# A change to a kernel

A Trainium2 kernel in raw Bass. Each change is traced through the code before it is run; then its result is given, and at the end why.

## The inputs

From the reference program:

~~~python
kernel_name = 'mk_decoder_postln_d1_seqx_r8_b4d205'
~~~

The reference program's inputs, by name, type and shape:

~~~text
x: float32 [32, 64, 128]
ctx_1024: float32 [32, 64, 128]
L0_attn_Wqkv: float32 [384, 128]
L0_attn_Wout: float32 [128, 128]
L0_xattn_Wq: float32 [128, 128]
L0_xattn_bq: float32 [128]
L0_xattn_Wk: float32 [128, 128]
L0_xattn_bk: float32 [128]
L0_xattn_Wv: float32 [128, 128]
L0_xattn_bv: float32 [128]
L0_xattn_Wo: float32 [128, 128]
L0_xattn_bo: float32 [128]
L0_ffn_Wr: float32 [128, 8]
L0_ffn_W1: float32 [8, 128, 512]
L0_ffn_b1: float32 [8, 512]
L0_ffn_W2: float32 [8, 512, 128]
L0_ffn_b2: float32 [8, 128]
~~~

## The kernel

This version passes the check below. Parts that the changes do not touch are left out, as marked.

~~~python
from contextlib import ExitStack
import concourse.bass as bass
from concourse import mybir
import numpy as np
F32 = mybir.dt.float32
ALU = mybir.AluOpType
ACT = mybir.ActivationFunctionType
AX = mybir.AxisListType
P = 128
BATCH, SEQ, D = 32, 64, 128
PAIRS = BATCH // 2
HEADS, DH = 16, 8
# ... lines 13 to 16 left out
E = 8
FF = 512
FJ = FF // P
TOPK = 2
CAP = int(SEQ / E * 1.25)
PSLOT = 2 * CAP
ESLOT = PAIRS * PSLOT
DSLOT = E * PSLOT
BSLOT = E * CAP
A, B = 0, 1
def need(eng, sem, count):
    if isinstance(count, int) and count <= 0:
        return
    eng.wait_ge(sem, count)
def capped(n):
    return min(n, PAIRS) if isinstance(n, int) else n
def peeled(eng, count, body, first=1):
    for m in range(first):
        body(m)
    with eng.Fori(first, count) as m:
        body(m)
# ... lines 38 to 47 left out
def decoder_kernel(nc, t_in, out):
    with ExitStack() as ctx:
        def sb(name, shape):
            return ctx.enter_context(nc.sbuf_tensor(name, shape, F32))
        def sem(name):
            return ctx.enter_context(nc.semaphore(name))
        def sem2(name):
            return [sem(name + "_self"), sem(name + "_cross")]
        xT = sb("xT", [P, PAIRS * P])
        cT = sb("cT", [P, PAIRS * P])
        xnat = sb("xnat", [P, PAIRS, D])
        x1b_all = sb("x1b_all", [P, PAIRS, D])
        x2_all = sb("x2_all", [P, PAIRS, D])
        logits = sb("logits", [P, PAIRS, E])
        ident = sb("ident", [P, P])
        hmask = sb("hmask", [P, 4, SEQ])
        before = sb("before", [P, P])
        rank = sb("rank", [P, E])
        slotno = sb("slotno", [P, PSLOT])
        wq = [sb("wq_self", [P, D]), sb("wq_cross", [P, D])]
        wk = [sb("wk_self", [P, D]), sb("wk_cross", [P, D])]
        wv = [sb("wv_self", [P, D]), sb("wv_cross", [P, D])]
        wo = [sb("wo_self", [P, D]), sb("wo_cross", [P, D])]
        ones_sel = sb("ones_sel", [P, 2, 32])
        bias = sb("bias", [P, 4])
        bo_row = sb("bo_row", [1, D])
        ones_row = sb("ones_row", [1, P])
        bv_cols = sb("bv_cols", [P, P])
        bo_all = sb("bo_all", [P, D])
        wr = sb("wr", [P, E])
        b1 = sb("b1", [P, E, FJ])
        b2 = sb("b2", [P, E])
# ... lines 80 to 82 left out
        QZ = [sb(f"QZ{n}", [P, 2, 4, SEQ]) for n in (A, B)]
        KM = [sb(f"KM{n}", [P, 2, 4, SEQ]) for n in (A, B)]
        VB = [sb(f"VB{n}", [P, 8, 96]) for n in (A, B)]
        MX = [sb(f"MX{n}", [P, 2, 8]) for n in (A, B)]
        PZ = [sb(f"PZ{n}", [P, 2, 8, SEQ]) for n in (A, B)]
# ... lines 88 to 91 left out
        R = [sb(f"R{n}", [P, D]) for n in (A, B)]
# ... lines 93 to 96 left out
        XN = [sb(f"XN{n}", [P, D]) for n in (A, B)]
        x2T = sb("x2T", [P, P])
        rmax = sb("rmax", [P, PAIRS])
        rz = sb("rz", [P, PAIRS, E])
        prob = sb("prob", [P, PAIRS, E])
        pick = [sb(f"pick{k}", [P, PAIRS, E]) for k in range(TOPK)]
        cand = sb("cand", [P, PAIRS, E])
# ... lines 104 to 118 stand in the diff
        S_bank = [bank[0], bank[1]]
        PT_bank = [bank[2], bank[3]]
        QV_bank = bank[4]
        K_bank = bank[5]
# ... lines 123 to 129 stand in the diff
        qv_done, k_done = sem2("qv_done"), sem2("k_done")
        qz_ready, vb_ready, km_ready = sem2("qz_ready"), sem2("vb_ready"), sem2("km_ready")
        s_done, mx_ready, z_ready, p_ready = sem2("s_done"), sem2("mx_ready"), sem2("z_ready"), sem2("p_ready")
        clip_go, clip_ready = [sem("clip_go0"), sem("clip_go1")], sem("clip_ready")
        t_done, pt_ready, pv_done = sem2("t_done"), sem2("pt_ready"), sem2("pv_done")
        den_ready, rec_ready, on_ready, y_done = sem("den_ready"), sem2("rec_ready"), sem2("on_ready"), sem2("y_done")
        r_ready, st_ready, mv_ready, ve_ready = sem2("r_ready"), sem2("st_ready"), sem2("mv_ready"), sem2("ve_ready")
        rs_ready, xn_ready, xt_done, xt_ready = sem2("rs_ready"), sem2("xn_ready"), sem2("xt_done"), sem2("xt_ready")
        x1b_ready, x2_kept, lg_done, lg_ready = sem("x1b_ready"), sem("x2_kept"), sem("lg_done"), sem("lg_ready")
# ... lines 139 to 158 stand in the diff
            def load(dst, name, s, view=None):
                src = t_in[name] if view is None else view
                sp.dma_start(dst, src).then_inc(s, 16)
                return 1
            half = PAIRS * P // 8
            n = load(xT[:, 0:half], "xT", first_in, t_in["xT"][:, 0:half])
            n += load(wq[A][:], "wq_self", first_in) + load(wk[A][:], "wk_self", first_in)
            n += load(wv[A][:], "wv_self", first_in) + load(hmask[:], "hmask", first_in)
            n += load(ident[:], "ident", first_in)
            assert n == FIRST
            n = load(wo[A][:], "wo_self", rest_in) + load(ones_sel[:], "ones_sel", rest_in) + load(xnat[:], "xnat", rest_in)
            n += load(xT[:, half:], "xT", rest_in, t_in["xT"][:, half:])
            n += load(cT[:], "cT", rest_in)
            for dst, name in ((wq[B], "wq_cross"), (wk[B], "wk_cross"), (wv[B], "wv_cross"), (wo[B], "wo_cross"),
                              (bias, "bias"), (bo_row, "bo_row"), (wr, "wr"), (b1, "b1"),
# ... lines 174 to 188 stand in the diff
                    sp.dma_start(out[bass.ds(2 * m + k, 1)].rearrange("o t c -> t (o c)"), res[k][:]).then_inc(out_done, 16)
            sp.wait_ge(out_done, 16 * PAIRS)
        @block.gpsimd
        def _(pool):
            for n in (A, B):
                nc.gpsimd.memset(QZ[n][:], 0.0)
                nc.gpsimd.memset(VB[n][:], 0.0)
# ... lines 196 to 203 stand in the diff
                nc.gpsimd.tensor_copy(xs[n][:], src.unsqueeze(2).broadcast_to([P, 2, 2, SEQ])).then_inc(xs_ready[n], 1)
            def power(n, u):
                need(pool, ve_ready[n], u + 1)
                nc.gpsimd.tensor_tensor(RS[n][:], VE[n][:], mhalf[:], ALU.pow).then_inc(rs_ready[n], 1)
            def clip(u, b):
                pool.wait_ge(zero_ready, 1)
# ... lines 210 to 212 left out
            def keep_x1(u):
                need(pool, xn_ready[A], u + 1)
                if isinstance(u, int):
                    pool.wait_ge(bo_ready, 1)
                nc.gpsimd.tensor_tensor(x1b_all[:, bass.ds(u, 1)].rearrange("p o c -> p (o c)"), XN[A][:],
                                        bo_all[:], ALU.add).then_inc(x1b_ready, 1)
            def keep_x2(u):
                need(pool, xn_ready[B], u + 1)
# ... lines 221 to 226 stand in the diff
                if u1 is not None:
                    clip(u1, 0)
                    clip(u1, 1)
                if u3 is not None:
                    power(B, u3)
                if u0 is not None:
                    stage(A, u0)
                if u3 is not None:
                    keep_x2(u3)
# ... lines 236 to 274 stand in the diff
                need(act, qv_done[n], u + 1)
                need(act, s_done[n], 2 * u)
                for g in range(4):
                    r = slice(32 * g, 32 * g + 32)
                    src = QV_bank[r, 0:P].rearrange("p (b q) -> p b q", b=2)
                    if n == A:
                        last = nc.scalar.activation(QZ[n][r, :, g], src, ACT.Copy)
                    else:
                        last = nc.scalar.activation(QZ[n][r, :, g], src, ACT.Identity, bias=bias[r, 0:1])
                last.then_inc(qz_ready[n], 1)
            def spread_values(n, u):
                need(act, pv_done[n], 2 * u)
                src = QV_bank[:, P:3 * P].rearrange("p (m g h d) -> p m g h d", g=2, h=2, d=DH)
                dst = VB[n][:].rearrange("p m (h j) -> p m h j", h=2)
                for hl in range(2):
                    r = slice(64 * hl, 64 * hl + 64)
                    last = nc.scalar.activation(dst[r, :, :, DH * hl:DH * hl + DH], src[r, :, :, hl], ACT.Copy)
                last.then_inc(vb_ready[n], 1)
# ... lines 293 to 296 left out
            def turned_probs(n, u, b):
                need(act, t_done[n], 2 * u + b + 1)
                need(act, pv_done[n], 2 * u + b - 1)
                nc.scalar.activation(PT[n][:, b].rearrange("p m q -> p (m q)"), PT_bank[n][:], ACT.Copy)\
                    .then_inc(pt_ready[n], 1)
            def turned_x(n, u):
                need(act, xt_done[n], u + 1)
                if n == A:
                    need(act, qv_done[B], u)
                    nc.scalar.activation(x1T[:].rearrange("p b q -> p (b q)"), Y_bank[:, P:2 * P], ACT.Copy)\
                        .then_inc(xt_ready[n], 1)
                else:
                    need(act, lg_done, u)
# ... lines 310 to 319 stand in the diff
                    exponentials(A, u1, 0)
                if u2 is not None:
# ... lines 322 to 327 stand in the diff
                if u1 is not None:
                    turned_probs(A, u1, 0)
                if u2 is not None:
# ... lines 331 to 357 stand in the diff
                    act.wait_ge(ye_done[k], m)
                nc.scalar.activation(HT[k][:, j], bank[j][:, 0:ESLOT], ACT.Relu,
                                     bias=b1[:, bass.ds(e, 1), j]).then_inc(h_ready_act, 1)
            def experts(m):
                for k in range(2):
                    e = 2 * m + k
                    for j in (0, 2):
                        hidden(e, k, j, m)
# ... lines 366 to 372 stand in the diff
                experts(m)
            def keep_turned(m):
                for k in range(2):
                    act.wait_ge(ygt_done[k], m + 1)
                    need(act, c_done[k], m)
                    nc.scalar.activation(yg[k][0:BSLOT].rearrange("p n c -> p (n c)"), bank[k][0:BSLOT, :], ACT.Copy)\
                        .then_inc(yg_ready[k], 1)
            peeled(act, PAIRS // 2, keep_turned)
        @block.tensor
        def _(pe):
            mm = nc.tensor.matmul
            def project(n, u):
                need(pe, xs_ready[n], u + 1)
                def bank_read(ready):
                    need(pe, ready[A], u if n == A else capped(u + 2))
                    need(pe, ready[B], u - 1 if n == A else u)
# ... lines 389 to 394 stand in the diff
                last.then_inc(qv_done[n], 1)
                bank_read(km_ready)
                mm(K_bank[:, 0:P], wk[n][:], xs[n][:, :, 0], start=True, stop=True).then_inc(k_done[n], 1)
            def scores(n, u, b):
                need(pe, qz_ready[n], u + 1)
                need(pe, km_ready[n], u + 1)
                need(pe, z_ready[n], 2 * u + b)
                for gp in range(2):
                    last = mm(S_bank[n][:, 256 * gp:256 * gp + 256], QZ[n][:, b, 2 * gp:2 * gp + 2], KM[n][:, b],
                              start=True, stop=True)
                last.then_inc(s_done[n], 1)
            def turn_probs(n, u, b):
                need(pe, clip_ready if n == A else p_ready[B], 2 * u + b + 1)
                need(pe, pt_ready[n], 2 * u + b)
                for m in range(4):
                    last = nc.tensor.transpose(PT_bank[n][:, P * m:P * m + P], PZ[n][:, b, 2 * m:2 * m + 2].rearrange("p h k -> p (h k)"), ident[:])
                last.then_inc(t_done[n], 1)
            def weigh_values(n, u, b):
                need(pe, pt_ready[n], 2 * u + b + 1)
                need(pe, vb_ready[n], u + 1)
                need(pe, on_ready[A], u if n == A else capped(u + 2))
                need(pe, on_ready[B], u - 1 if n == A else u)
                for col, sums in ((0, False), (P, True)):
                    for hp in range(2):
                        for g in range(4):
                            w = ones_sel[:, hp] if sums else VB[n][:, 4 * b + g, 32 * hp:32 * hp + 32]
                            q = SEQ * (g % 2)
                            last = mm(O_bank[32 * g:32 * g + 32, col + SEQ * b:col + SEQ * b + SEQ], w,
                                      PT[n][:, b, 2 * (g // 2) + hp, q:q + SEQ], start=(hp == 0), stop=(hp == 1))
# ... lines 424 to 555 stand in the diff
            def mask_keys(n, u):
                need(dve, k_done[n], u + 1)
                need(dve, s_done[n], 2 * u)
                src = K_bank[:, 0:P].rearrange("p (b k) -> p b k", b=2)
                if n == A:
                    V.tensor_tensor(KM[n][:], src.unsqueeze(2).broadcast_to([P, 2, 4, SEQ]), headed(hmask[:], 2), ALU.mult)\
                        .then_inc(km_ready[n], 1)
                else:
                    for b in range(2):
                        last = V.scalar_tensor_tensor(KM[n][:, b], headed(src[:, b], 4), bias[:, 1:2], hmask[:],
                                                      ALU.add, ALU.mult)
                    last.then_inc(km_ready[n], 1)
            def row_max(n, u, b):
                need(dve, s_done[n], 2 * u + b + 1)
                V.tensor_reduce(MX[n][:, b], S_bank[n][:].rearrange("p (h k) -> p h k", k=SEQ), AX.X, ALU.max)\
                    .then_inc(mx_ready[n], 1)
            def less_max(n, u, b):
                need(dve, mx_ready[n], 2 * u + b + 1)
                need(dve, t_done[n], 2 * u + b - 1)
                V.tensor_tensor(PZ[n][:, b], S_bank[n][:].rearrange("p (h k) -> p h k", k=SEQ),
                                MX[n][:, b].unsqueeze(2).broadcast_to([P, 8, SEQ]), ALU.subtract).then_inc(z_ready[n], 1)
            def normalise(n, u):
                need(dve, pv_done[n], 2 * u + 2)
                den = O_bank[:, P:2 * P]
                if n == A:
                    V.tensor_scalar(DEN[:], den, SOFTMAX_EPS, None, ALU.add).then_inc(den_ready, 1)
                    need(dve, den_ready, u + 1)
                    den = DEN[:]
                V.reciprocal(REC[n][:], den).then_inc(rec_ready[n], 1)
                need(dve, rec_ready[n], u + 1)
                need(dve, y_done[n], u)
                V.tensor_tensor(ON[n][:], O_bank[:, 0:P], REC[n][:], ALU.mult).then_inc(on_ready[n], 1)
            def residual(n, u):
                need(dve, y_done[n], u + 1)
                if n == A:
                    x = xnat[:, bass.ds(u, 1)]
                else:
                    need(dve, x1b_ready, u + 1)
                    x = x1b_all[:, bass.ds(u, 1)]
                V.tensor_tensor(R[n][:], Y_bank[:, 0:D], x.rearrange("p o c -> p (o c)"), ALU.add).then_inc(r_ready[n], 1)
                need(dve, r_ready[n], u + 1)
                V.bn_stats(ST[n][:], R[n][:]).then_inc(st_ready[n], 1)
                dve.wait_ge(rest_in, 16 * REST)
                need(dve, st_ready[n], u + 1)
                V.bn_aggr(MV[n][:], ST[n][:]).then_inc(mv_ready[n], 1)
                need(dve, mv_ready[n], u + 1)
                V.tensor_scalar(VE[n][:], MV[n][:, 1:2], LN_EPS, None, ALU.add).then_inc(ve_ready[n], 1)
            def layer_norm(n, u):
                need(dve, rs_ready[n], u + 1)
                need(dve, xt_done[n], u)
                need(dve, x1b_ready if n == A else x2_kept, u)
# ... lines 607 to 637 stand in the diff
                    mask_keys(A, u0)
                if u1 is not None:
                    residual(A, u1)
            pipeline(dve, iteration)
# ... lines 642 to 646 left out
            wide = lambda t: t[:].unsqueeze(2).broadcast_to([P, PAIRS, E])
            dve.wait_ge(lg_ready, PAIRS)
            then(V.tensor_reduce(rmax[:], logits[:], AX.X, ALU.max))
            V.tensor_tensor(rz[:], logits[:], wide(rmax), ALU.subtract).then_inc(rz_ready, 1)
            dve.wait_ge(rexp_ready, 1)
            then(V.tensor_reduce(rmax[:], prob[:], AX.X, ALU.add))
            then(V.reciprocal(rmax[:], rmax[:]))
            then(V.tensor_tensor(prob[:], prob[:], wide(rmax), ALU.mult))
            left = prob
            for k in range(TOPK):
                then(V.tensor_reduce(rmax[:], left[:], AX.X, ALU.max))
                then(V.tensor_tensor(cand[:], left[:], wide(rmax), ALU.is_equal))
                then(V.tensor_tensor(cand[:], cand[:], headed(rank[:], PAIRS), ALU.mult))
                then(V.tensor_reduce(rmax[:], cand[:], AX.X, ALU.max))
                then(V.tensor_tensor(pick[k][:], cand[:], wide(rmax), ALU.is_equal))
                if k == 0:
                    flat = lambda t: t[:].rearrange("p u e -> p (u e)")
                    then(V.scalar_tensor_tensor(flat(rz), flat(pick[0]), -2.0, flat(prob), ALU.mult, ALU.add))
# ... lines 665 to 684 stand in the diff
                    for j in (1, 3):
                        dve.wait_ge(h_done, FJ * e + j + 1)
                        if not isinstance(m, int) or m > 0:
                            dve.wait_ge(ye_done[k], m)
                        V.tensor_scalar(HT[k][:, j], bank[j][:, 0:ESLOT], b1[:, bass.ds(e, 1), j], 0.0, ALU.add, ALU.max)\
                            .then_inc(h_ready_dve, 1)
                    if k == 0 and (not isinstance(m, int) or m > 0):
# ... lines 692 to 698 stand in the diff
                experts(m)
            odd_result(E // 2 - 1)
            def sum_stats(k, m):
                dve.wait_ge(c_done[k], m + 1)
                need(dve, res_ready[k], m)
                V.tensor_tensor(R[k][:], bank[6 + k][:, 0:D], x2_all[:, bass.ds(2 * m + k, 1)].rearrange("p o c -> p (o c)"),
                                ALU.add).then_inc(fr_ready[k], 1)
                dve.wait_ge(fr_ready[k], m + 1)
                V.bn_stats(ST[k][:], R[k][:]).then_inc(fst[k], 1)
                dve.wait_ge(rest_in, 16 * REST)
                dve.wait_ge(fst[k], m + 1)
                V.bn_aggr(MV[k][:], ST[k][:]).then_inc(fmv[k], 1)
                dve.wait_ge(fmv[k], m + 1)
                V.tensor_scalar(VE[k][:], MV[k][:, 1:2], LN_EPS, None, ALU.add).then_inc(fve[k], 1)
            def finish(m):
                for k in range(2):
                    sum_stats(k, m)
                for k in range(2):
                    dve.wait_ge(frs[k], m + 1)
                    need(dve, out_done, 32 * m)
                    V.tensor_scalar(res[k][:], R[k][:], MV[k][:, 0:1], RS[k][:], ALU.subtract, ALU.mult)\
                        .then_inc(res_ready[k], 1)
            peeled(dve, PAIRS // 2, finish)
FIRST = 6
REST = 17
def kernel(x, ctx_1024, L0_attn_Wqkv, L0_attn_Wout, L0_xattn_Wq, L0_xattn_bq, L0_xattn_Wk, L0_xattn_bk, L0_xattn_Wv,
# ... lines 725 to 734 left out
    slot = np.where(batch[:, None, None] == np.arange(2)[None, :, None], np.arange(CAP)[None, None, :], -2)
    arrays = {
        "xT": c(x.reshape(PAIRS * P, D).T),
        "cT": c(ctx_1024.reshape(PAIRS * P, D).T),
        "xnat": c(x.reshape(PAIRS, P, D).transpose(1, 0, 2)),
        "wq_self": c(wqkv[:, 0:D]), "wk_self": c(wqkv[:, D:2 * D]), "wv_self": c(wqkv[:, 2 * D:3 * D]),
# ... lines 741 to 743 left out
        "bias": c(np.stack([np.asarray(b) for b in (L0_xattn_bq, L0_xattn_bk, L0_xattn_bv, L0_xattn_bo)], axis=1)),
        "bo_row": c(np.asarray(L0_xattn_bo)[None, :]),
        "wr": c(np.asarray(L0_ffn_Wr)),
        "w1": c(np.asarray(L0_ffn_W1)), "w2": c(np.asarray(L0_ffn_W2)),
        "b1": c(np.asarray(L0_ffn_b1).reshape(E, FJ, P).transpose(2, 0, 1)),
        "b2": c(np.asarray(L0_ffn_b2).T),
        "ident": np.eye(P, dtype=f),
        "hmask": c(np.broadcast_to((hh[:, None, None] == np.arange(4)[None, :, None]), (P, 4, SEQ)).astype(f)),
        "ones_sel": c(np.broadcast_to((np.arange(4)[None, None, :, None] == 2 * np.arange(2)[None, :, None, None]
                                       + batch[:, None, None, None]), (P, 2, 4, DH)).reshape(P, 2, 32).astype(f)),
        "before": ((tok[:, None] < tok[None, :]) & (batch[:, None] == batch[None, :])).astype(f),
        "rank": c(np.broadcast_to(E - np.arange(E), (P, E)).astype(f)),
# ... lines 756 to 758 left out
    t_in = {k: nc.dram_tensor(f"in_{k}", v.shape, F32, kind="ExternalInput").ap() for k, v in arrays.items()}
# ... lines 760 to 763 left out
~~~

## The check

Each version is built for the chip and then run in the instruction-level simulator with its race detector on. The run must end, and the outputs must be finite and agree with the reference within bounds. A version can fail by a data race, a semaphore race, a deadlock, NaN or inf, wrong values, a read of memory that it has not written, or a refusal by the build. The simulator fills memory that was never written with NaN and refuses most reads of bytes that still belong to an earlier tile. The race detector takes semaphore waits and drains, with what follows from them, as order. Queue order serves between TensorE's matmuls and transposes, except in the row-tile case below; on another engine it does not order a compute instruction's write after an earlier compute instruction's read, whatever the distance. It also counts as data races, when nothing orders them, two engines on one PSUM bank and 32-partition quadrant, reads included; two matmuls from different row tiles of one tiling mode into one bank and quadrant; and two Pool instructions in which different Q7 cores both read or both write the same 16 partitions, the cores being counted from each operand's start partition. A wait on an engine's compute instruction covers its earlier compute instructions. Most reads of SBUF or PSUM bytes last written under another tensor's name are refused, padding included.

## Change 1, to the kernel above

~~~diff
--- before.py
+++ after.py
@@ -104,15 +104,13 @@
         chosen = sb("chosen", [P, PAIRS, E])
         gate = sb("gate", [P, PAIRS, E])
         place = sb("place", [P, PAIRS, E])
-        disp = sb("disp", [P, PAIRS, E, PSLOT])
-        gdisp = sb("gdisp", [P, PAIRS, E, PSLOT])
-        x2s = [sb(f"x2s{n}", [P, D]) for n in range(2)]
+        disp = sb("disp", [P, PAIRS, 2, E, CAP])
+        gdisp = sb("gdisp", [P, PAIRS, 2, E, CAP])
         buf = sb("buf", [P, E, ESLOT])
-        yexp = sb("yexp", [P, E, ESLOT])
-        w1 = [sb(f"w1_{n}", [P, FF]) for n in range(2)]
-        w2 = [sb(f"w2_{n}", [P, FJ, D]) for n in range(2)]
+        yexp = sb("yexp", [P, 2 * PAIRS, E, CAP])
+        w1 = sb("w1", [P, E, FF])
+        w2 = sb("w2", [P, E, FJ, D])
         HT = [sb(f"HT{n}", [P, FJ, ESLOT]) for n in range(2)]
-        yg_in = [sb(f"yg_in{n}", [P, 4, BSLOT]) for n in range(2)]
         yg = [sb(f"yg{n}", [P, 4, P]) for n in range(2)]
         res = [sb(f"res{n}", [P, D]) for n in range(2)]
         bank = [ctx.enter_context(nc.psum_tensor(f"bank{n}", [P, 512], F32)) for n in range(8)]
@@ -123,7 +121,7 @@
         O_bank = bank[6]
         Y_bank = bank[7]
         first_in, rest_in, out_done = sem("first_in"), sem("rest_in"), sem("out_done")
-        w_in = [sem("w_in0"), sem("w_in1")]
+        w_in = sem("w_in")
         zero_ready, bv_ready = sem("zero_ready"), sem("bv_ready")
         bo_sum, bo_ready = sem("bo_sum"), sem("bo_ready")
         xs_ready = sem2("xs_ready")
@@ -139,20 +137,30 @@
         ye_done = [sem("ye_done0"), sem("ye_done1")]
         h_done, h_ready_act, h_ready_dve = sem("h_done"), sem("h_ready_act"), sem("h_ready_dve")
         y_ready = [sem("yexp_ready0"), sem("yexp_ready1")]
-        x2s_ready = [sem("x2s_ready0"), sem("x2s_ready1")]
         d_done = [sem("d_done0"), sem("d_done1")]
         buf_ready = [sem("buf_ready0"), sem("buf_ready1")]
-        ygin_ready = [sem("ygin_ready0"), sem("ygin_ready1")]
         ygt_done = [sem("ygt_done0"), sem("ygt_done1")]
         yg_ready = [sem("yg_ready0"), sem("yg_ready1")]
         c_done = [sem("c_done0"), sem("c_done1")]
         fr_ready, fst, fmv = [sem("fr0"), sem("fr1")], [sem("fst0"), sem("fst1")], [sem("fmv0"), sem("fmv1")]
         fve, frs, res_ready = [sem("fve0"), sem("fve1")], [sem("frs0"), sem("frs1")], [sem("res0"), sem("res1")]
         router, rz_ready, rexp_ready = sem("router"), sem("rz_ready"), sem("rexp_ready")
-        chosen_ready, pos_done, disp_ready, gdisp_ready = sem("chosen_ready"), sem("pos_done"), sem("disp_ready"), sem("gdisp_ready")
+        chosen_ready, pos_done, gate_ready, disp_ready, gdisp_ready = sem("chosen_ready"), sem("pos_done"), sem("gate_ready"), sem("disp_ready"), sem("gdisp_ready")
         def headed(ap, n):
             return ap.unsqueeze(1).broadcast_to([ap.shape[0], n, *ap.shape[1:]])
         xt_view = [t[:, :].rearrange("p (u b k) -> p u b k", b=2, k=SEQ) for t in (xT, cT)]
+        def by_slot(t):
+            return t[:].unsqueeze(3).broadcast_to([P, PAIRS, E, CAP])
+        def slots_of(u):
+            v = buf[:].rearrange("p e (u b s) -> p u e b s", b=2, s=CAP)
+            return v[:, bass.ds(u, 1)].rearrange("p o e b s -> p (o e) b s")
+        def dispatched(ps):
+            return ps[:, 0:DSLOT].rearrange("p (b e s) -> p e b s", b=2, s=CAP)
+        def expert_result(e):
+            v = yexp[:].rearrange("p n e s -> p e n s")
+            return v[:, bass.ds(e, 1)].rearrange("p o n s -> p (o n) s")
+        def result(ps):
+            return ps[:, 0:ESLOT].rearrange("p (n s) -> p n s", s=CAP)
         block = ctx.enter_context(nc.Block())
         @block.sync
         def _(sp):
@@ -174,15 +182,8 @@
                               (b2, "b2"), (before, "before"), (rank, "rank"), (slotno, "slotno")):
                 n += load(dst[:], name, rest_in)
             assert n == REST
-            def weights(e, k):
-                sp.dma_start(w1[k][:], t_in["w1"][bass.ds(e, 1)].rearrange("o c f -> c (o f)")).then_inc(w_in[k], 16)
-                sp.dma_start(w2[k][:], t_in["w2"][bass.ds(e, 1)].rearrange("o (j p) c -> p (o j) c", p=P)).then_inc(w_in[k], 16)
-            weights(0, 0)
-            weights(1, 1)
-            with sp.Fori(1, E // 2) as m:
-                for k in range(2):
-                    sp.wait_ge(ye_done[k], m)
-                    weights(2 * m + k, k)
+            sp.dma_start(w1[:], t_in["w1"].rearrange("e c f -> c e f")).then_inc(w_in, 16)
+            sp.dma_start(w2[:], t_in["w2"].rearrange("e (j p) c -> p e j c", p=P)).then_inc(w_in, 16)
             with sp.Fori(0, PAIRS // 2) as m:
                 for k in range(2):
                     sp.wait_ge(res_ready[k], m + 1)
@@ -196,8 +197,6 @@
             nc.gpsimd.memset(mhalf[:], -0.5)
             nc.gpsimd.memset(ones_row[:], 1.0).then_inc(zero_ready, 1)
             pool.wait_ge(zero_ready, 1)
-            pool.wait_ge(rest_in, 16 * REST)
-            nc.gpsimd.tensor_copy(bv_cols[:], bias[:, 2:3].broadcast_to([P, P])).then_inc(bv_ready, 1)
             def stage(n, u):
                 need(pool, k_done[n], u)
                 src = xt_view[n][:, bass.ds(u, 1)].rearrange("p o b k -> p (o b) k")
@@ -221,6 +220,9 @@
                 nc.gpsimd.tensor_copy(x2_all[:, bass.ds(u, 1)].rearrange("p o c -> p (o c)"), XN[B][:])\
                     .then_inc(x2_kept, 1)
             def iteration(u0, u1, u2, u3):
+                if isinstance(u1, int) and u1 == 0:
+                    pool.wait_ge(rest_in, 16 * REST)
+                    nc.gpsimd.tensor_copy(bv_cols[:], bias[:, 2:3].broadcast_to([P, P])).then_inc(bv_ready, 1)
                 if u2 is not None:
                     stage(B, u2)
                     keep_x1(u2)
@@ -236,39 +238,16 @@
                 if u1 is not None:
                     power(A, u1)
             pipeline(pool, iteration)
-            pool.wait_ge(x2_kept, PAIRS)
-            def copy_x2(p, k):
-                nc.gpsimd.tensor_copy(x2s[k][:], x2_all[:, bass.ds(p, 1)].rearrange("p o c -> p (o c)"))\
-                    .then_inc(x2s_ready[k], 1)
-            for k in range(2):
-                copy_x2(k, k)
-            with pool.Fori(1, PAIRS // 2) as m:
-                for k in range(2):
-                    pool.wait_ge(d_done[k], m)
-                    copy_x2(2 * m + k, k)
-            pool.wait_ge(gdisp_ready, 1)
-            for k in range(2):
-                pool.wait_ge(y_ready[k], E // 2)
-            yv = yexp[:].rearrange("p e (u b s) -> p u b e s", b=2, s=CAP)
-            gv = gdisp[:].rearrange("p u e (b s) -> p u b e s", b=2)
-            def copy_yg(p, k):
-                d = yg_in[k][:].rearrange("p n (e s) -> p n e s", s=CAP)
-                for b in range(2):
-                    nc.gpsimd.tensor_copy(d[:, b], yv[:, bass.ds(p, 1), b].rearrange("p o e s -> p (o e) s"))
-                    last = nc.gpsimd.tensor_copy(d[:, 2 + b], gv[:, bass.ds(p, 1), b].rearrange("p o e s -> p (o e) s"))
-                last.then_inc(ygin_ready[k], 1)
+            pool.wait_ge(gate_ready, 1)
+            pool.wait_ge(disp_ready, 2)
+            for b in range(2):
+                nc.gpsimd.tensor_tensor(gdisp[:, :, b], disp[:, :, b], by_slot(gate), ALU.mult).then_inc(gdisp_ready, 1)
             def final_power(k, m):
                 pool.wait_ge(fve[k], m + 1)
                 nc.gpsimd.tensor_tensor(RS[k][:], VE[k][:], mhalf[:], ALU.pow).then_inc(frs[k], 1)
-            for k in range(2):
-                copy_yg(k, k)
-            with pool.Fori(1, PAIRS // 2) as m:
+            with pool.Fori(0, PAIRS // 2) as m:
                 for k in range(2):
-                    pool.wait_ge(ygt_done[k], m)
-                    copy_yg(2 * m + k, k)
-                    final_power(k, m - 1)
-            for k in range(2):
-                final_power(k, PAIRS // 2 - 1)
+                    final_power(k, m)
         @block.scalar
         def _(act):
             def spread_queries(n, u):
@@ -310,10 +289,9 @@
                     nc.scalar.activation(x2T[:], Y_bank[:, P:2 * P], ACT.Copy).then_inc(xt_ready[n], 1)
             def keep_logits(u):
                 need(act, lg_done, u + 1)
-                nc.scalar.activation(logits[:, bass.ds(u, 1)].rearrange("p o e -> p (o e)"), Y_bank[:, 2 * P:2 * P + E],
+                nc.scalar.activation(logits[:, bass.ds(u, 1)].rearrange("p o e -> p (o e)"), QV_bank[:, 3 * P:3 * P + E],
                                      ACT.Copy).then_inc(lg_ready, 1)
             act.wait_ge(first_in, 16 * FIRST)
-            act.wait_ge(rest_in, 16 * REST)
             act.wait_ge(zero_ready, 1)
             def iteration(u0, u1, u2, u3):
                 if u1 is not None:
@@ -322,6 +300,8 @@
                     turned_x(A, u2)
                 if u1 is not None:
                     exponentials(A, u1, 1)
+                if isinstance(u2, int) and u2 == 0:
+                    act.wait_ge(rest_in, 16 * REST)
                 if u2 is not None:
                     spread_queries(B, u2)
                     spread_values(B, u2)
@@ -331,27 +311,24 @@
                     exponentials(B, u2, 0)
                 if u1 is not None:
                     turned_probs(A, u1, 1)
-                if u3 is not None:
-                    turned_x(B, u3)
                 if u2 is not None:
                     exponentials(B, u2, 1)
                 if u0 is not None:
                     spread_queries(A, u0)
                     spread_values(A, u0)
+                if u3 is not None:
+                    turned_x(B, u3)
                 if u2 is not None:
                     turned_probs(B, u2, 0)
+                    turned_probs(B, u2, 1)
                 if u3 is not None:
                     keep_logits(u3)
-                if u2 is not None:
-                    turned_probs(B, u2, 1)
             pipeline(act, iteration)
             act.wait_ge(rz_ready, 1)
             nc.scalar.activation(prob[:], rz[:], ACT.Exp).then_inc(rexp_ready, 1)
-            bufv = buf[:].rearrange("p e (u s) -> p u e s", s=PSLOT)
             with act.Fori(0, PAIRS // 2) as m:
                 act.wait_ge(d_done[0], m + 1)
-                nc.scalar.activation(bufv[:, bass.ds(2 * m, 1)].rearrange("p o e s -> p (o e) s"),
-                                     bank[0][:, 0:DSLOT].rearrange("p (e s) -> p e s", s=PSLOT), ACT.Copy).then_inc(buf_ready[0], 1)
+                nc.scalar.activation(slots_of(2 * m), dispatched(bank[0]), ACT.Copy).then_inc(buf_ready[0], 1)
             def hidden(e, k, j, m):
                 act.wait_ge(h_done, FJ * e + j + 1)
                 if not isinstance(m, int) or m > 0:
@@ -366,7 +343,7 @@
                     if k == 0:
                         continue
                     act.wait_ge(ye_done[0], m + 1)
-                    nc.scalar.activation(yexp[:, bass.ds(2 * m, 1)].rearrange("p o s -> p (o s)"), bank[4][:, 0:ESLOT],
+                    nc.scalar.activation(expert_result(2 * m), result(bank[4]),
                                          ACT.Identity, bias=b2[:, bass.ds(2 * m, 1)]).then_inc(y_ready[0], 1)
             experts(0)
             with act.Fori(1, E // 2) as m:
@@ -389,6 +366,7 @@
                 if n == B:
                     need(pe, xt_ready[A], u + 1)
                 bank_read(vb_ready)
+                need(pe, lg_ready, u - 3 if n == A else u - 1)
                 mm(QV_bank[:, 0:P], wq[n][:], xs[A][:, :, 0] if n == A else x1T[:], start=True, stop=True)
                 for b in range(2):
                     last = mm(QV_bank[:, P * (b + 1):P * (b + 2)], xs[n][:, b], wv[n][:], start=True, stop=True)
@@ -424,132 +402,119 @@
                 last.then_inc(pv_done[n], 1)
             def project_out(n, u):
                 need(pe, on_ready[n], u + 1)
-                if n == A:
-                    need(pe, lg_ready, u - 1)
-                    need(pe, xt_ready[A], u)
-                else:
-                    need(pe, xt_ready[A], capped(u + 2))
-                    need(pe, lg_ready, u)
+                need(pe, xt_ready[A], u if n == A else capped(u + 2))
+                need(pe, xt_ready[B], u - 1 if n == A else u)
                 mm(Y_bank[:, 0:D], ON[n][:], wo[n][:], start=True, stop=True).then_inc(y_done[n], 1)
             def turn_x(n, u):
                 need(pe, xn_ready[n], u + 1)
                 nc.tensor.transpose(Y_bank[:, P:2 * P], XN[n][:], ident[:]).then_inc(xt_done[n], 1)
             def route(u):
                 need(pe, xt_ready[B], u + 1)
-                mm(Y_bank[:, 2 * P:2 * P + E], x2T[:], wr[:], start=True, stop=True).then_inc(lg_done, 1)
+                need(pe, vb_ready[A], capped(u + 4))
+                need(pe, vb_ready[B], capped(u + 2))
+                mm(QV_bank[:, 3 * P:3 * P + E], x2T[:], wr[:], start=True, stop=True).then_inc(lg_done, 1)
             pe.wait_ge(first_in, 16 * FIRST)
-            def iteration(u0, u1, u2, u3):
-                if u1 is not None:
-                    scores(A, u1, 0)
-                if u3 is not None:
-                    weigh_values(B, u3, 0)
-                if u2 is not None:
-                    turn_x(A, u2)
-                if u1 is not None:
-                    scores(A, u1, 1)
-                if u3 is not None:
-                    weigh_values(B, u3, 1)
-                if u2 is not None:
-                    project(B, u2)
-                if u1 is not None:
-                    turn_probs(A, u1, 0)
-                if u3 is not None:
-                    project_out(B, u3)
-                if u2 is not None:
-                    scores(B, u2, 0)
-                if u1 is not None:
-                    turn_probs(A, u1, 1)
-                    weigh_values(A, u1, 0)
-                if u3 is not None:
-                    turn_x(B, u3)
-                if u2 is not None:
-                    scores(B, u2, 1)
-                if u1 is not None:
-                    weigh_values(A, u1, 1)
-                if u0 is not None:
-                    project(A, u0)
-                if u2 is not None:
-                    turn_probs(B, u2, 0)
-                if u3 is not None:
-                    route(u3)
-                if u1 is not None:
-                    project_out(A, u1)
-                if u2 is not None:
-                    turn_probs(B, u2, 1)
             def bias_out():
                 pe.wait_ge(rest_in, 16 * REST)
                 pe.wait_ge(bv_ready, 1)
                 pe.wait_ge(zero_ready, 1)
                 mm(Y_bank[:, 3 * P:4 * P], bv_cols[:], wo[B][:], start=True, stop=False)
                 mm(Y_bank[:, 3 * P:4 * P], ones_row[:], bo_row[:], start=False, stop=True).then_inc(bo_sum, 1)
-            pe.wait_ge(zero_ready, 1)
-            bias_out()
-            pe.wait_ge(bo_ready, 1)
+            def iteration(u0, u1, u2, u3):
+                if isinstance(u1, int) and u1 == 0:
+                    bias_out()
+                    pe.wait_ge(bo_ready, 1)
+                if u1 is not None:
+                    scores(A, u1, 0)
+                if u3 is not None:
+                    weigh_values(B, u3, 0)
+                if u2 is not None:
+                    turn_x(A, u2)
+                if u1 is not None:
+                    scores(A, u1, 1)
+                if u3 is not None:
+                    weigh_values(B, u3, 1)
+                if u2 is not None:
+                    project(B, u2)
+                if u1 is not None:
+                    turn_probs(A, u1, 0)
+                if u2 is not None:
+                    scores(B, u2, 0)
+                if u1 is not None:
+                    turn_probs(A, u1, 1)
+                if u3 is not None:
+                    project_out(B, u3)
+                if u1 is not None:
+                    weigh_values(A, u1, 0)
+                if u2 is not None:
+                    scores(B, u2, 1)
+                if u1 is not None:
+                    weigh_values(A, u1, 1)
+                if u0 is not None:
+                    project(A, u0)
+                if u3 is not None:
+                    turn_x(B, u3)
+                if u2 is not None:
+                    turn_probs(B, u2, 0)
+                if u1 is not None:
+                    project_out(A, u1)
+                if u2 is not None:
+                    turn_probs(B, u2, 1)
+                if u3 is not None:
+                    route(u3)
             pipeline(pe, iteration)
             pe.wait_ge(chosen_ready, 1)
             mm(bank[6][:, 0:PAIRS * E], before[:], chosen[:].rearrange("p u e -> p (u e)"), start=True, stop=True)\
                 .then_inc(pos_done, 1)
-            pe.wait_ge(disp_ready, 1)
-            def dispatch(m):
-                for k in range(2):
-                    need(pe, x2s_ready[k], m + 1)
-                    need(pe, buf_ready[k], m)
-                    mm(bank[k][:, 0:DSLOT], x2s[k][:], disp[:, bass.ds(2 * m + k, 1)].rearrange("p o e s -> p (o e s)"),
-                       start=True, stop=True).then_inc(d_done[k], 1)
-            peeled(pe, PAIRS // 2, dispatch)
+            pe.wait_ge(disp_ready, 2)
+            pe.wait_ge(x2_kept, PAIRS)
+            for p in range(PAIRS):
+                need(pe, buf_ready[p % 2], p // 2)
+                mm(bank[p % 2][:, 0:DSLOT], x2_all[:, p], disp[:, p].rearrange("p b e s -> p (b e s)"),
+                   start=True, stop=True).then_inc(d_done[p % 2], 1)
             for k in range(2):
                 pe.wait_ge(buf_ready[k], PAIRS // 2)
-            def up(e, k, m):
-                pe.wait_ge(w_in[k], 32 * m + 32)
+            pe.wait_ge(w_in, 32)
+            def up(e):
                 for j in range(FJ):
-                    if not (isinstance(e, int) and e == 0):
-                        pe.wait_ge(h_ready_act if j % 2 == 0 else h_ready_dve, 2 * e + (j // 2 + 1) - 2)
-                    mm(bank[j][:, 0:ESLOT], w1[k][:, P * j:P * j + P], buf[:, bass.ds(e, 1)].rearrange("p o s -> p (o s)"),
-                       start=True, stop=True).then_inc(h_done, 1)
-            def down(e, k, m):
+                    need(pe, h_ready_act if j % 2 == 0 else h_ready_dve, 2 * (e - 1) + j // 2 + 1)
+                    mm(bank[j][:, 0:ESLOT], w1[:, e, P * j:P * j + P], buf[:, e], start=True, stop=True)\
+                        .then_inc(h_done, 1)
+            def down(e):
                 pe.wait_ge(h_ready_act, 2 * e + 2)
                 pe.wait_ge(h_ready_dve, 2 * e + 2)
-                if not (isinstance(m, int) and m == 0):
-                    pe.wait_ge(y_ready[k], m)
+                need(pe, y_ready[e % 2], e // 2)
                 for j in range(FJ):
-                    last = mm(bank[4 + k][:, 0:ESLOT], w2[k][:, j], HT[k][:, j], start=(j == 0), stop=(j == FJ - 1))
-                last.then_inc(ye_done[k], 1)
-            up(0, 0, 0)
-            up(1, 1, 0)
-            down(0, 0, 0)
-            def two_experts(m):
-                up(2 * m, 0, m)
-                down(2 * m - 1, 1, m - 1)
-                up(2 * m + 1, 1, m)
-                down(2 * m, 0, m)
-            two_experts(1)
-            with pe.Fori(2, E // 2) as m:
-                two_experts(m)
-            down(E - 1, 1, E // 2 - 1)
-            def turn_pair(k, m):
-                pe.wait_ge(ygin_ready[k], m + 1)
-                if not (isinstance(m, int) and m == 0):
-                    pe.wait_ge(yg_ready[k], m)
-                for n in range(4):
-                    last = nc.tensor.transpose(bank[k][0:BSLOT, P * n:P * n + P], yg_in[k][:, n], ident[:])
+                    last = mm(bank[4 + e % 2][:, 0:ESLOT], w2[:, e, j], HT[e % 2][:, j], start=(j == 0), stop=(j == FJ - 1))
+                last.then_inc(ye_done[e % 2], 1)
+            up(0)
+            for e in range(1, E):
+                up(e)
+                down(e - 1)
+            down(E - 1)
+            pe.wait_ge(gdisp_ready, 2)
+            for k in range(2):
+                pe.wait_ge(y_ready[k], E // 2)
+            def turn_pair(p):
+                k = p % 2
+                need(pe, yg_ready[k], p // 2)
+                for b in range(2):
+                    nc.tensor.transpose(bank[k][0:BSLOT, P * b:P * b + P], yexp[:, 2 * p + b].rearrange("p e s -> p (e s)"), ident[:])
+                    last = nc.tensor.transpose(bank[k][0:BSLOT, P * (2 + b):P * (3 + b)],
+                                               gdisp[:, p, b].rearrange("p e s -> p (e s)"), ident[:])
                 last.then_inc(ygt_done[k], 1)
-            def combine(k, m):
-                pe.wait_ge(yg_ready[k], m + 1)
-                need(pe, fr_ready[k], m)
+            def combine(p):
+                k = p % 2
+                pe.wait_ge(yg_ready[k], p // 2 + 1)
+                need(pe, fr_ready[k], p // 2)
                 for b in range(2):
                     last = mm(bank[6 + k][:, 0:D], yg[k][0:BSLOT, 2 + b], yg[k][0:BSLOT, b], start=(b == 0), stop=(b == 1))
                 last.then_inc(c_done[k], 1)
-            for k in range(2):
-                turn_pair(k, 0)
-            def pairs(m):
-                for k in range(2):
-                    combine(k, m - 1)
-                    turn_pair(k, m)
-            pairs(1)
-            with pe.Fori(2, PAIRS // 2) as m:
-                pairs(m)
-            for k in range(2):
-                combine(k, PAIRS // 2 - 1)
+            turn_pair(0)
+            for p in range(1, PAIRS):
+                turn_pair(p)
+                combine(p - 1)
+            combine(PAIRS - 1)
         @block.vector
         def _(dve):
             V = nc.vector
@@ -607,31 +572,32 @@
                 V.tensor_scalar(XN[n][:], R[n][:], MV[n][:, 0:1], RS[n][:], ALU.subtract, ALU.mult)\
                     .then_inc(xn_ready[n], 1)
             dve.wait_ge(first_in, 16 * FIRST)
-            dve.wait_ge(bo_sum, 1)
-            V.tensor_copy(bo_all[:], Y_bank[:, 3 * P:4 * P]).then_inc(bo_ready, 1)
             def iteration(u0, u1, u2, u3):
+                if isinstance(u1, int) and u1 == 0:
+                    dve.wait_ge(bo_sum, 1)
+                    V.tensor_copy(bo_all[:], Y_bank[:, 3 * P:4 * P]).then_inc(bo_ready, 1)
                 if u1 is not None:
                     row_max(A, u1, 0)
+                if u2 is not None:
+                    layer_norm(A, u2)
+                if u1 is not None:
                     less_max(A, u1, 0)
-                if u2 is not None:
-                    layer_norm(A, u2)
-                if u1 is not None:
                     row_max(A, u1, 1)
                     less_max(A, u1, 1)
+                if u2 is not None:
+                    mask_keys(B, u2)
                 if u3 is not None:
                     normalise(B, u3)
-                if u2 is not None:
-                    mask_keys(B, u2)
-                if u3 is not None:
-                    residual(B, u3)
                 if u2 is not None:
                     row_max(B, u2, 0)
                     less_max(B, u2, 0)
                 if u3 is not None:
-                    layer_norm(B, u3)
+                    residual(B, u3)
                 if u2 is not None:
                     row_max(B, u2, 1)
                     less_max(B, u2, 1)
+                if u3 is not None:
+                    layer_norm(B, u3)
                 if u1 is not None:
                     normalise(A, u1)
                 if u0 is not None:
@@ -665,20 +631,16 @@
                     left = rz
             V.tensor_tensor(chosen[:], pick[0][:], pick[1][:], ALU.add).then_inc(chosen_ready, 1)
             dve.wait_ge(chosen_ready, 1)
-            V.tensor_tensor(gate[:], prob[:], chosen[:], ALU.mult)
+            V.tensor_tensor(gate[:], prob[:], chosen[:], ALU.mult).then_inc(gate_ready, 1)
             dve.wait_ge(pos_done, 1)
             then(V.scalar_tensor_tensor(flat(place), bank[6][:, 0:PAIRS * E], 1.0, flat(chosen), ALU.add, ALU.mult))
             then(V.tensor_scalar(place[:], place[:], -1.0, None, ALU.add))
-            V.tensor_tensor(disp[:].rearrange("p u e s -> p (u e) s"), headed(slotno[:], PAIRS * E),
-                            flat(place).unsqueeze(2).broadcast_to([P, PAIRS * E, PSLOT]), ALU.is_equal).then_inc(disp_ready, 1)
-            dve.wait_ge(disp_ready, 1)
-            bufv = buf[:].rearrange("p e (u s) -> p u e s", s=PSLOT)
+            for b in range(2):
+                V.tensor_tensor(disp[:, :, b], slotno[:, CAP * b:CAP * b + CAP].unsqueeze(1).unsqueeze(1).broadcast_to([P, PAIRS, E, CAP]),
+                                by_slot(place), ALU.is_equal).then_inc(disp_ready, 1)
             with dve.Fori(0, PAIRS // 2) as m:
                 dve.wait_ge(d_done[1], m + 1)
-                V.tensor_copy(bufv[:, bass.ds(2 * m + 1, 1)].rearrange("p o e s -> p (o e) s"),
-                              bank[1][:, 0:DSLOT].rearrange("p (e s) -> p e s", s=PSLOT)).then_inc(buf_ready[1], 1)
-            V.tensor_tensor(gdisp[:].rearrange("p u e s -> p (u e) s"), disp[:].rearrange("p u e s -> p (u e) s"),
-                            flat(gate).unsqueeze(2).broadcast_to([P, PAIRS * E, PSLOT]), ALU.mult).then_inc(gdisp_ready, 1)
+                V.tensor_copy(slots_of(2 * m + 1), dispatched(bank[1])).then_inc(buf_ready[1], 1)
             def experts(m):
                 for k in range(2):
                     e = 2 * m + k
@@ -692,7 +654,7 @@
                         odd_result(m - 1)
             def odd_result(m):
                 dve.wait_ge(ye_done[1], m + 1)
-                V.tensor_scalar(yexp[:, bass.ds(2 * m + 1, 1)].rearrange("p o s -> p (o s)"), bank[5][:, 0:ESLOT],
+                V.tensor_scalar(expert_result(2 * m + 1), result(bank[5]),
                                 b2[:, bass.ds(2 * m + 1, 1)], None, ALU.add).then_inc(y_ready[1], 1)
             experts(0)
             with dve.Fori(1, E // 2) as m:
~~~

### Trace

1. Hunks in order:
 - Tiles: `disp`/`gdisp` become [P,16,2,8,10]; `x2s` and `yg_in` go; `yexp` is [P,32,8,10]; `w1`, `w2` hold all experts.
 - Semaphores: single `w_in`; `gate_ready` added; `x2s_ready`, `ygin_ready` removed; view helpers added.
 - SP: two whole-weight DMAs.
 - Pool: `bv_cols` moves to u1 == 0; `gdisp` is computed here; copies removed.
 - ACT: the `rest_in` wait moves to u2 == 0; logits come from `QV_bank[:, 3P:3P+E]`; order changed.
 - PE: waits in `project`, `project_out`, `route`; order changed; MoE loops unrolled.
 - DVE: order changed; `bo_all` moves to u1 == 0; `disp` written in two halves.

2. Sizes: CAP=10, PSLOT=20, ESLOT=320, DSLOT=160, BSLOT=80. `w1` and `w2` take 16384 bytes each per partition (previously 4096 each over both slots), growth 24576. Removed are `x2s` (1024) and `yg_in` (2560). A rough sum of the visible tiles is near 165 KiB, well below the roughly 208 KiB that the Trainium skill (SBUF page) calls usable.

3. Do the moved loads still arrive first? `pipeline` is left out; the offsets `capped(u + 2)`, `u - 1` fit u0=t, u1=t-1, u2=t-2, u3=t-3 with an integer prologue. At t=0 PE runs `project(A,0)` on `wq`, `wk`, `wv`, `xs`, all from `first_in`. `xT[:, 0:256]` covers pairs 0 and 1; Pool waits `rest_in` at t=1, before `stage(A,2)`. `wo`, `ones_sel` on PE follow `bias_out`, which waits `rest_in`, `bv_ready` and `zero_ready`. DVE reads `xnat` first in `residual(A,0)` at t=1, after `bo_sum`, which follows PE's `rest_in` wait. ACT first reads `bias` in `spread_queries(B,0)`, after its new wait. Every moved read has a covering wait.

4. Is Y_bank safe around `bias_out`? PE writes columns 384:512 at t=1, DVE copies them and increments `bo_ready`, and PE waits for it before going on. No earlier Y_bank use exists.

5. Logits now share QV_bank with projections. Can PE write while ACT reads them? At trip t, `project(B,t-2)` waits `lg_ready >= t-3`; the latest route is pair t-4, count t-3. `project(A,t)` also waits t-3. For t=10 both demand 7, pairs 0..6. The other way, `route(u)` waits `vb_ready[A] >= capped(u+4)`, covering `project(A,u+3)`, and `vb_ready[B] >= capped(u+2)`, covering `project(B,u+1)`. At t=18, u=15, both cap at 16, which is reached. `spread_values` follows `spread_queries` on ACT, so its count covers both reads. Each QV matmul is start and stop alone, so clearing the bank's bits loses no sum.

6. Y_bank with the new order. `project_out(B,t-3)` waits `xt_ready[A] >= t-1`, covering `turn_x(A,t-2)`, whose `xn_ready[A]` follows DVE's `residual(A,t-2)`; it also waits `xt_ready[B] >= t-3`. `turn_x(B,t-3)` waits `xn_ready[B]`, after `residual(B)`. `project_out(A,t-1)` waits `xt_ready[B] >= t-2`, exactly that transpose. The next `turn_x(A)` then has ACT's B read covered by that wait. ACT and DVE reads alternate through these same counts. At t=18 `capped(17)`=16 is met. No open pair.

7. Can the new orders cycle? A middle trip:
 - `turn_x(A,u2)` needs `layer_norm(A,u2)`, which DVE places after `row_max(A,u1,0)`; that needs only `scores(A,u1,0)`, issued first.
 - `scores(A,u1,1)` needs `less_max(A,u1,0)`, next on DVE.
 - `project(B)` feeds `mask_keys(B)` and ACT's spreads; `normalise(B,u3)` needs `weigh_values(B,u3,1)`, already issued.
 - `turn_probs(A,u1,1)` needs `turned_probs(A,u1,0)`, before `exponentials(B,u2,0)` on ACT.
 - `project_out(B)` follows, then DVE's `residual(B)`; Pool's `power(B)` precedes `stage(A,u0)`, and PE's `project(A)` is later than `project_out(B)`.
 - `weigh_values(A,u1,1)` needs `turned_probs(A,u1,1)`, waiting on `exponentials(B,u2,0)`, fed by `scores(B,u2,0)`, earlier.
 - `turn_x(B)` needs `layer_norm(B)`, after `row_max(B,u2,1)`, fed by `scores(B,u2,1)`, earlier.
 - `turn_probs(B,u2,1)` needs `turned_probs(B,u2,0)`, which ACT reaches after `turned_x(B)`.
 Each wait points to an earlier item, so no cycle appears.

8. Same-engine overwrites on DVE: `layer_norm(A,u2)` reads R[A]; `residual(A,u1)` writes it after `y_done[A] >= u1+1`, which descends from `on_ready[A]`, a later DVE instruction than the layer norm. R[B] closes likewise through `on_ready[B]`.

9. Dispatch layout. `disp[:, :, b]` is [P,16,8,10]; the slice `slotno[:, 10b:10b+10]` matches the (batch, slot) constant. Matmul columns are (b,e,s); `dispatched` reorders to e,b,s and `slots_of` writes `buf` as (u,b,s). Unchosen places are -1 and other batches hold -2, so no false match. PE waits `disp_ready` 2 and `x2_kept` 16. Bank p%2 is reused after `buf_ready[p%2] >= p//2`; p=14 demands 7. All 16 pairs of `buf` are written before `buf_ready` 8.

10. Experts. `w_in` 32 is the full count of both DMAs. For e=1, j=0, `up` waits `h_ready_act` 1; j=2 waits 2; e=0 gives -1 and 0, skipped. `down(e)` waits `y_ready[e%2] >= e//2`: e=7 needs 3, given by `odd_result(2)`, which DVE runs after hidden 6. ACT's hidden 7 waits `ye_done[1]` 3 from `down(5)`, issued before `up(7)`. `expert_result` writes [P,32,10] at stride 80, matching `result`; all eight experts fill `yexp`.

11. `gdisp` on Pool: SBUF only, legal; waits `gate_ready` and `disp_ready` 2. Both halves start at partition 0, so each core keeps its own partitions. PE waits `gdisp_ready` 2 and `y_ready` 4 twice; those counts also cover ACT's and DVE's last reads of banks 0 and 1. `yexp[:, 2p+b]` and `gdisp[:, p, b]` are both 80 columns in (e,s) order, so the contraction agrees. Bank k reuse waits `yg_ready`; bank 6+k waits `fr_ready`. Pool's RS write waits `fve[k] >= m+1`, after DVE's earlier RS reads.

12. Riskiest new access: logits in QV_bank, closed by `need(pe, lg_ready, u - 3 if n == A else u - 1)` and the two `vb_ready` waits in `route`. The unseen `pipeline` leaves some doubt. The forecast is a pass.

Verdict before the run: it passes the check (chance of passing: 86 in 100).

### Result

The version failed with a data race.

~~~text
RaceCondition: Single-core race (core 0)
READ(xT) without proper synchronization with prior op WRITE(xT) that updates first_in to 16, but this READ only waited on first_in >= 0. The prior op is SDMA packets on HWDGE queue of SP (qSPDynamicHW) engines 0,1,2,3,4,5,6,7,8,9,10,11,12,13,14,15 (#0 on engine 0).
Prior Instruction I-52 :  SP DMACopy out=[dt.float32@xT_set:[[2048, 128], [1, 256]]] in=[dt.float32@in_xT_set:[[2048, 128], [1, 256]]] queue=qSPDynamicHW mode=Copy oob_is_err=True cce_op=AluOpType.bypass single_packet=False ant_dge_precooked=True  update:S[first_in]+=16
Current Instruction I-112 :  PL TensorCopy wait:S[zero_ready]>=1 out=[dt.float32@xs0_set:[[256, 128], [1, 256]]] in=[dt.float32@xT_set:[[2048, 128], [64, 2], [0, 2], [1, 64]]]  update:S[xs_ready_self]++1
~~~

## Trying a fix

The message names Pool's first staging copy: it reads `xT` into `xs0` while the SP load I-52 of the first 256 columns, which raises `first_in` to 16, may still be writing. Pool's only wait there is `zero_ready` >= 1, set by its own memsets. The passing version waited for `rest_in` before `stage` was defined; change 1 moved that wait into `iteration` under `u1 == 0`. Likely `stage(A, 0)` runs one trip earlier, with `u1` None. Step 3 names `first_in` as the source, but only PE, ACT and DVE wait for it. Pool needs all six loads, 16 * FIRST = 96, because a smaller count could mix increments of several DMAs. One wait before the pipeline supplies this and leaves the late `rest_in` wait in place, which still covers `bias`, `cT` and the later `xT` columns.

~~~diff
--- before.py
+++ after.py
@@ -198,4 +198,5 @@
             nc.gpsimd.memset(ones_row[:], 1.0).then_inc(zero_ready, 1)
             pool.wait_ge(zero_ready, 1)
+            pool.wait_ge(first_in, 16 * FIRST)
             def stage(n, u):
                 need(pool, k_done[n], u)
~~~

The wait puts the full landing of the first `xT` columns before Pool's first copy. Exactly six loads raise `first_in`, so 96 is reached, and SP waits for nothing before issuing them: no deadlock arises. Pair 1 and later stay behind `rest_in`. The remaining risk is a second fault hidden by this early stop, in the new bank orders or the unrolled experts; their printed counts close, so a pass is likely. Chance of passing: 85 in 100.

The patched version passed the check.

The run confirms that the race is gone and that the moved `rest_in` wait can stay late; the patched version was not run on a chip. The patch cures the fault: Pool now waits for the six loads before its first copy of `xT`. It gives up none of the change. The trip timing in the try rests on the left-out `pipeline`. No other printed place shows the same slip.

## Why change 1 failed

The data of a DMA that SP issues count as landed for an engine only after a wait that cannot pass before the DMA's last write: a wait for its full semaphore count, a wait for a count that is ordered after that write, or a wait reached by a chain from one of these. Before the change, Pool's early `rest_in` wait likely served: a strongly ordered increment lands after earlier writes of its DMA engine, as the Trainium skill (DMA page) states. On a chip the copy could read stale bytes, though the bad read was not run there.

The trace in hindsight. Step 3 went wrong. It took the load on `first_in` as already landed for Pool, yet no printed Pool line of the failing version waits on `first_in`. Its words that `xs` is "from `first_in`" are also false: `xs` is written by Pool's copy out of `xT`. PE's projection depends on Pool's `xs_ready`, so PE's own wait cannot order Pool's earlier read.

Step 1 listed the moved `bv_cols` block without the wait that went with it. The diff shows both lines removed just before `def stage`, which leaves `pool.wait_ge(zero_ready, 1)` as the last wait. Following trip t=0 on Pool alone would have shown `stage(A, 0)` with no DMA wait.

Step 3's closing claim that "Every moved read has a covering wait" is therefore false, and step 12 put the greatest risk elsewhere, in the logits in `QV_bank`. The patched version passed with those waits untouched.

To carry over. When a wait on a late load is moved past an engine's first work, look for that same engine's own wait on the earlier load it reads; waits on the same semaphore by other engines do not order it unless a chain leads from them to the read.
